# Dense graph attention layer with ELU, residual add and layer normalisation

A Trainium2 kernel in raw Bass, and a series of changes to it. Each change is traced through the code, then its result is given.

The kernel multiplies the inputs by `w_ext` into PSUM, copies `h` and the two attention scores into `y3`, and factors the softmax weight of a pair, up to a factor common to its row, into `max(r, q)` times `f`, with `f` folded into `y3`. For each of four chunks of 1024 rows it runs 32 steps: the scalar engine turns `adj_ring` slots into `mask_ring` (the vector engine does the very first), the vector engine writes masked weights into the eight slots of `p_ring`, and the tensor engine sums them against `y3` into `acc(c)`, which alternates between PSUM banks 0 to 3 and 4 to 7. While one chunk is summed, the vector, Pool and scalar engines normalise the previous one, apply ELU, add `x_sb` and do the layer normalisation. Every order between engines, and every read after write on one engine, is carried by semaphores such as `mask_ready`, `p_ready`, `p_used` and `x_landed`.

## The reference

~~~python
import numpy as np
import jax
import jax.numpy as jnp
def _softmax(x, axis=-1):
    return jax.nn.softmax(x, axis=axis)
def _gelu(x):
    return jax.nn.gelu(x, approximate=True)
def _silu(x):
    return jax.nn.silu(x)
def _sigmoid(x):
    return jax.nn.sigmoid(x)
def _layernorm(x, axis=-1, eps=1e-05):
    m = jnp.mean(x, axis=axis, keepdims=True)
    v = jnp.var(x, axis=axis, keepdims=True)
    return (x - m) / jnp.sqrt(v + eps)
def _scatter_add(tgt, idx, src, axis=0):
    return tgt.at[idx].add(src)
def _segment_sum(src, seg, n):
    return jax.ops.segment_sum(src, seg, n)
kernel_name = 'mk_adj_resnorm_d1_adj_r2_044b35'
def setup_inputs(seed: int=0):
    np.random.seed(seed)
    _w = jnp.asarray
    def _rec_inputs():
        import jax
        import jax.numpy as jnp
        _gk = jax.random.key(seed)
        x = -0.0005207 + 1.001 * jax.random.normal(jax.random.fold_in(_gk, 1), (4096, 128), jnp.float32)
        _a = jax.random.bernoulli(jax.random.fold_in(_gk, 2), 0.00390625, (4096, 4096))
        adj = _a.astype(jnp.int32)
        return (x, adj)
    x, adj = _rec_inputs()
    def _L0_gnn_setup():
        import jax, jax.numpy as jnp
        import numpy as np
        N = 4096
        IN_F = 128
        OUT_F = 128
        ALPHA = 0.2
        NEG_INF = -1000000000000.0
        def _xavier(key, shape, gain=1.414):
            fan_in, fan_out = (shape[0], shape[1])
            bound = gain * np.sqrt(6.0 / (fan_in + fan_out))
            return jax.random.uniform(key, shape, jnp.float32, -bound, bound)
        key = jax.random.key(seed)
        k1, k2, k3, k4 = jax.random.split(key, 4)
        inp = jax.random.normal(k1, (N, IN_F), jnp.float32)
        adj = jax.random.randint(k2, (N, N), 0, 2, jnp.int32)
        W = _xavier(k3, (IN_F, OUT_F))
        a = _xavier(k4, (2 * OUT_F, 1))
        return {'inp': inp, 'adj': adj, 'W': W, 'a': a}
    _L0_gnn_all = _L0_gnn_setup()
    _L0_gnn_in = {k: v for k, v in _L0_gnn_all.items() if k in ('W', 'a')}
    del _L0_gnn_all
    return {'x': x, 'adj': adj, 'L0_gnn_W': _L0_gnn_in['W'], 'L0_gnn_a': _L0_gnn_in['a']}
def reference(x, adj, L0_gnn_W, L0_gnn_a):
    import jax
    import jax.numpy as jnp
    def _L0_gnn_ref(inp, adj, W, a):
        import jax, jax.numpy as jnp
        import numpy as np
        N = 4096
        IN_F = 128
        OUT_F = 128
        ALPHA = 0.2
        NEG_INF = -1000000000000.0
        def _xavier(key, shape, gain=1.414):
            fan_in, fan_out = (shape[0], shape[1])
            bound = gain * np.sqrt(6.0 / (fan_in + fan_out))
            return jax.random.uniform(key, shape, jnp.float32, -bound, bound)
        h = inp @ W
        a1 = a[:OUT_F, 0]
        a2 = a[OUT_F:, 0]
        s1 = h @ a1
        s2 = h @ a2
        e = jax.nn.leaky_relu(s1[:, None] + s2[None, :], negative_slope=ALPHA)
        att = jnp.where(adj > 0, e, NEG_INF)
        att = jax.nn.softmax(att, axis=1)
        h_prime = att @ h
        return jax.nn.elu(h_prime)
    x = _layernorm(x + _L0_gnn_ref(x, adj, L0_gnn_W, L0_gnn_a), axis=-1)
    return x
_drawn_inputs = setup_inputs
def setup_inputs(seed=0):
    import zlib
    import numpy as np
    out = dict(_drawn_inputs(seed))
    spreads = {}
    factors = {}
    for name, (base, spread) in spreads.items():
        noise = np.random.default_rng([zlib.crc32(name.encode()), seed]).standard_normal(out[name].shape)
        drawn = base * np.exp(spread * noise) if base else spread * noise
        out[name] = jnp.asarray(drawn.astype(out[name].dtype))
    for name, factor in factors.items():
        out[name] = (out[name] * factor).astype(out[name].dtype)
    return out
~~~

## The kernel

This version passes the check below.

~~~python
from contextlib import ExitStack
import numpy as np
import concourse.bass as bass
from concourse import mybir
F32 = mybir.dt.float32
BF16 = mybir.dt.bfloat16
I32 = mybir.dt.int32
ALU = mybir.AluOpType
ACT = mybir.ActivationFunctionType
AX = mybir.AxisListType
P = 128
N = 4096
TILES = 8
ROWS = TILES * P
CHUNKS = N // ROWS
STEPS = N // P
PAIR = 2
UNITS = STEPS // PAIR
ADJ_RING = 4
BODY = ADJ_RING
TURNS = UNITS // BODY
MASK_RING = BODY
P_RING = PAIR * BODY
GROUP = 2
GROUPS = TILES // GROUP
GROUPED = 8
WARMING = 9
HSUM_AT = 5
TOTALS_AT = 7
EXP_AT = 1
RESIDUAL_AT, MOMENTS_AT, RESULT_AT = 3, 4, 6
YW = P + 1
HW = P + 2
YS = 132
BANK = 512
SLOT = 256
ALPHA = 0.2
LIFT = 60.0
CUT = float(np.exp(np.float64(LIFT + 1.0)))
STEEP = 1.0e6
EPS = 1e-5
def gat_layer(nc, x_rows, x_cols, packed, adj, out, r_dram):
    with ExitStack() as ctx:
        def sb(name, shape, dt=F32):
            return ctx.enter_context(nc.sbuf_tensor(name, shape, dt))
        def sem(name):
            return ctx.enter_context(nc.semaphore(name))
        xT = sb("xT", [P, N])
        weights = sb("weights", [P, 3 * P + 4])
        wT, a_sb = weights[:, 0:P], weights[:, P:P + 2]
        w_ext, ident = weights[:, P + 2:2 * P + 4], weights[:, 2 * P + 4:3 * P + 4]
        ones_row = sb("ones_row", [1, P])
        ones_sq = sb("ones_sq", [P, P])
        wa = sb("wa", [P, 2])
        wa1_wide = sb("wa1_wide", [P, P])
        halves = sb("halves", [P, N // 2])
        warm = sb("warm", [P, BANK], BF16)
        table_junk = sb("table_junk", [P, 1])
        x_sum_wide = sb("x_sum_wide", [P, P])
        s2 = sb("s2", [P, STEPS])
        s1 = sb("s1", [P, STEPS])
        r_cols = sb("r_cols", [P, STEPS])
        r_turned_sb = sb("r_turned_sb", [STEPS, P])
        part_max = sb("part_max", [P, 1])
        top_one = sb("top_one", [1, 1])
        q_bias = sb("q_bias", [P, 1])
        f_bias = sb("f_bias", [P, 1])
        q = sb("q", [P, STEPS])
        f = sb("f", [P, STEPS])
        r = sb("r", [P, N])
        h_sum = sb("h_sum", [P, P])
        y = sb("y", [P, STEPS * YS])
        adj_ring = sb("adj_ring", [P, ADJ_RING, PAIR, ROWS], I32)
        mask_ring = sb("mask_ring", [P, MASK_RING, PAIR, ROWS], BF16)
        p_ring = sb("p_ring", [P, P_RING, ROWS])
        x_sb = sb("x_sb", [P, 2, ROWS])
        empty = sb("empty", [P, TILES])
        total = sb("total", [P, TILES])
        scale = sb("scale", [P, TILES])
        num = sb("num", [P, ROWS])
        h_new = sb("h_new", [P, ROWS])
        exp_h = sb("exp_h", [P, ROWS])
        part_sum = sb("part_sum", [P, ROWS])
        resid = sb("resid", [P, ROWS])
        stats = sb("stats", [P, TILES, 6])
        moments = sb("moments", [P, TILES, 2])
        eps_col = sb("eps_col", [P, 1])
        sigm_bias = sb("sigm_bias", [P, 1])
        var_eps = sb("var_eps", [P, TILES])
        power = sb("power", [P, TILES])
        rstd = sb("rstd", [P, TILES])
        res = sb("res", [P, 2, ROWS])
        ps = ctx.enter_context(nc.psum_tensor("ps", [P, 8 * BANK], F32))
        def acc(chunk):
            half = (chunk % 2) * 4 * BANK
            return ps[:, half:half + 4 * BANK].rearrange("p (n c) -> p n c", c=SLOT)
        y3 = y[:, :].rearrange("p (t c) -> p t c", c=YS)
        small_bank = ps[:, 3 * BANK:4 * BANK]
        wa_ps = small_bank[:, 0:2]
        top_ps = small_bank[:, 2:3]
        max_ps = small_bank[0:1, P:2 * P]
        s1_ps = ps[:, 0:ROWS]
        r_turned_ps = ps[0:STEPS, 4 * BANK:4 * BANK + P]
        hsum_ps = ps[:, 5 * BANK:5 * BANK + P]
        warm_ps = ps[:, 0:BANK]
        w_landed = sem("w_landed")
        xT_landed = [sem(f"xT_landed{c}") for c in range(CHUNKS)]
        adj_landed = [sem(f"adj_landed{s}") for s in range(ADJ_RING)]
        x_landed = [sem("x_landed0"), sem("x_landed1")]
        stored = [sem("stored0"), sem("stored1")]
        last_stored = sem("last_stored")
        consts_set = sem("consts_set")
        wa_summed = sem("wa_summed")
        wa_copied = sem("wa_copied")
        wa1_spread = sem("wa1_spread")
        xsum_done = sem("xsum_done")
        xsum_spread = sem("xsum_spread")
        s2_copied = sem("s2_copied")
        part_max_done = sem("part_max_done")
        max_turned = sem("max_turned")
        top_found = sem("top_found")
        top_spread = sem("top_spread")
        bias_ready = sem("bias_ready")
        qf_ready = sem("qf_ready")
        s1_summed = sem("s1_summed")
        s1_copied = sem("s1_copied")
        r_cols_raw = sem("r_cols_raw")
        r_cols_cut = sem("r_cols_cut")
        r_turned = sem("r_turned")
        r_rows_ready = sem("r_rows_ready")
        r_stored = sem("r_stored")
        r_landed = sem("r_landed")
        r_raw = sem("r_raw")
        r_ready = sem("r_ready")
        hsum_summed = sem("hsum_summed")
        hsum_copied = sem("hsum_copied")
        h_summed = sem("h_summed")
        h_copied = [sem("h_copied_even"), sem("h_copied_odd")]
        y_first = sem("y_first")
        y_ready = sem("y_ready")
        warm_set = sem("warm_set")
        wa_set = sem("wa_set")
        first_mask = sem("first_mask")
        mask_ready = sem("mask_ready")
        p_ready = sem("p_ready")
        p_used = sem("p_used")
        last_sums = sem("last_sums")
        empty_found = sem("empty_found")
        total_done = sem("total_done")
        scale_ready = sem("scale_ready")
        num_ready = sem("num_ready")
        h_new_ready = sem("h_new_ready")
        exp_ready = sem("exp_ready")
        part_ready = sem("part_ready")
        resid_ready = sem("resid_ready")
        stats_ready = sem("stats_ready")
        moments_ready = sem("moments_ready")
        var_ready = sem("var_ready")
        rstd_ready = sem("rstd_ready")
        res_ready = sem("res_ready")
        last_res_ready = sem("last_res_ready")
        block = ctx.enter_context(nc.Block())
        @block.sync
        def _(sp):
            sp.dma_start(weights[:], packed).then_inc(w_landed, 16)
            for c in range(CHUNKS):
                sp.dma_start(xT[:, c * ROWS:(c + 1) * ROWS], x_cols[:, c * ROWS:(c + 1) * ROWS]).then_inc(xT_landed[c], 16)
            for s in range(ADJ_RING):
                sp.dma_start(adj_ring[:, s], adj[s]).then_inc(adj_landed[s], 16)
            with sp.Fori(1, CHUNKS * TURNS) as turn:
                for s in range(BODY):
                    sp.wait_ge(mask_ready, turn * BODY + (s - ADJ_RING + 1))
                    sp.dma_start(adj_ring[:, s], adj[bass.ds(turn * BODY + s, 1)].rearrange("u p k i -> p (u k) i")
                                 ).then_inc(adj_landed[s], 16)
            for g in range(GROUPS):
                cols = slice(g * GROUP * P, (g + 1) * GROUP * P)
                sp.wait_ge(last_res_ready, g + 1)
                sp.dma_start(out[CHUNKS - 1][:, cols], res[:, (CHUNKS - 1) % 2, cols]).then_inc(last_stored, 16)
            sp.wait_ge(last_stored, 16 * GROUPS)
        @block.gpsimd
        def _(pool):
            for c in range(CHUNKS):
                pool.wait_ge(xT_landed[c], 16)
            width = N // 2
            nc.gpsimd.tensor_tensor(halves[:, 0:width], xT[:, 0:width], xT[:, width:N], ALU.add).then_inc(xsum_done, 1)
            folds = 1
            while width > 1:
                width //= 2
                pool.wait_ge(xsum_done, folds)
                nc.gpsimd.tensor_tensor(halves[:, 0:width], halves[:, 0:width], halves[:, width:2 * width], ALU.add
                                        ).then_inc(xsum_done, 1)
                folds += 1
            pool.wait_ge(xsum_done, folds)
            pool.wait_ge(consts_set, 1)
            nc.gpsimd.tensor_scalar(x_sum_wide[:], ones_sq[:], halves[:, 0:1], None, ALU.mult).then_inc(xsum_spread, 1)
            for c in range(2):
                pool.dma_start(x_sb[:, c], x_rows[c]).then_inc(x_landed[c], 16)
            pool.wait_ge(r_rows_ready, 1)
            pool.dma_start(r_dram, r_turned_sb[:]).then_inc(r_stored, 16)
            pool.wait_ge(r_stored, 16)
            r_line = r_dram.rearrange("t p -> (t p)").unsqueeze(0)
            pool.dma_start(r[:, ROWS:N], r_line[:, ROWS:N].broadcast_to([P, N - ROWS])).then_inc(r_landed, 16)
            pool.wait_ge(qf_ready, 2)
            for c in range(1, CHUNKS):
                t = slice(c * TILES, (c + 1) * TILES)
                pool.wait_ge(h_copied[c % 2], c // 2 + 1)
                if c % 2 == 0:
                    pool.wait_ge(part_max_done, 1)
                nc.gpsimd.tensor_tensor(y3[:, t, 0:P], y3[:, t, 0:P],
                                        f[:, t].unsqueeze(2).broadcast_to([P, TILES, P]), ALU.mult).then_inc(y_ready, 1)
            def rows_of(tensor, tiles):
                return tensor[:, tiles[0] * P:(tiles[-1] + 1) * P]
            def new_h(g, before, tiles):
                t = slice(tiles[0], tiles[-1] + 1)
                pool.wait_ge(scale_ready, g + 1)
                pool.wait_ge(num_ready, g + 1)
                if before:
                    pool.wait_ge(resid_ready, before)
                nc.gpsimd.tensor_tensor(rows_of(h_new, tiles).rearrange("p (n c) -> p n c", c=P),
                                        rows_of(num, tiles).rearrange("p (n c) -> p n c", c=P),
                                        scale[:, t].unsqueeze(2).broadcast_to([P, len(tiles), P]), ALU.mult
                                        ).then_inc(h_new_ready, 1)
            def inverse_deviation(g, before, tiles):
                t = slice(tiles[0], tiles[-1] + 1)
                pool.wait_ge(moments_ready, g + 1)
                nc.gpsimd.tensor_scalar(var_eps[:, t], moments[:, t, 1], EPS, None, ALU.add).then_inc(var_ready, 1)
                pool.wait_ge(var_ready, g + 1)
                if before:
                    pool.wait_ge(res_ready, before)
                nc.gpsimd.tensor_tensor(rstd[:, t], var_eps[:, t], power[:, t], ALU.pow).then_inc(rstd_ready, 1)
            for c in range(CHUNKS - 1):
                new_h(c, c, range(TILES))
                pool.wait_ge(part_ready, c + 1)
                if c + 2 < CHUNKS:
                    pool.dma_start(x_sb[:, c % 2], x_rows[c + 2]).then_inc(x_landed[c % 2], 16)
                inverse_deviation(c, c, range(TILES))
                pool.wait_ge(res_ready, c + 1)
                pool.dma_start(out[c], res[:, c % 2]).then_inc(stored[c % 2], 16)
            groups = [range(g * GROUP, (g + 1) * GROUP) for g in range(GROUPS)]
            for g in range(GROUPS + 1):
                if g < GROUPS:
                    new_h(CHUNKS - 1 + g, CHUNKS - 1, groups[g])
                if g >= 1:
                    inverse_deviation(CHUNKS - 2 + g, CHUNKS - 1, groups[g - 1])
            pool.wait_ge(stored[0], 32)
            pool.wait_ge(stored[1], 16)
        @block.scalar
        def _(act):
            act.wait_ge(consts_set, 1)
            nc.scalar.activation(table_junk[:], eps_col[:], ACT.Exp)
            for c in (1, 3):
                act.wait_ge(h_summed, c + 1)
                nc.scalar.copy(y3[:, c * TILES:(c + 1) * TILES, 0:HW], acc(c)[:, :, 0:HW]).then_inc(h_copied[1], 1)
            act.wait_ge(s2_copied, 1)
            act.wait_ge(bias_ready, 2)
            nc.scalar.activation(f[:], s2[:], ACT.Exp, bias=f_bias[:], scale=ALPHA).then_inc(qf_ready, 1)
            act.wait_ge(s1_summed, 1)
            nc.scalar.activation(r[:, 0:ROWS], s1_ps, ACT.Exp, bias=q_bias[:], scale=-(1.0 - ALPHA)).then_inc(r_raw, 1)
            nc.scalar.activation(q[:], s2[:], ACT.Exp, bias=q_bias[:], scale=1.0 - ALPHA).then_inc(qf_ready, 1)
            act.wait_ge(s1_copied, 1)
            nc.scalar.activation(r_cols[:], s1[:], ACT.Exp, bias=q_bias[:], scale=-(1.0 - ALPHA)).then_inc(r_cols_raw, 1)
            def mask(s, landed, count=1):
                act.wait_ge(adj_landed[s], landed)
                nc.scalar.activation(mask_ring[:, s], adj_ring[:, s], ACT.Sigmoid,
                                     bias=sigm_bias[:], scale=STEEP).then_inc(mask_ready, count)
            def exp_of_h(g, before, tiles):
                cols = slice(tiles[0] * P, (tiles[-1] + 1) * P)
                act.wait_ge(h_new_ready, g + 1)
                if before:
                    act.wait_ge(part_ready, before)
                nc.scalar.activation(exp_h[:, cols], h_new[:, cols], ACT.Exp).then_inc(exp_ready, 1)
            for c in range(CHUNKS):
                for s in range(BODY):
                    unit = c * UNITS + s
                    if unit == 0:
                        act.wait_ge(first_mask, 1)
                        continue
                    if unit >= MASK_RING:
                        act.wait_ge(p_ready, PAIR * (unit - MASK_RING + 1))
                    mask(s, 16 * (c * TURNS + 1), 2 if unit == 1 else 1)
                def turn_of_masks(turn, exp_of=None):
                    for s in range(BODY):
                        act.wait_ge(p_ready, turn * (PAIR * BODY) + PAIR * (s - MASK_RING + 1))
                        mask(s, turn * 16 + 16)
                        if exp_of is not None and s == EXP_AT:
                            exp_of_h(exp_of, exp_of, range(TILES))
                if c >= 1:
                    turn_of_masks(c * TURNS + 1, c - 1)
                with act.Fori(c * TURNS + (2 if c >= 1 else 1), (c + 1) * TURNS) as turn:
                    turn_of_masks(turn)
            nc.scalar.activation(table_junk[:], eps_col[:], ACT.Exp)
            for g in range(GROUPS):
                exp_of_h(CHUNKS - 1 + g, CHUNKS - 1, range(g * GROUP, (g + 1) * GROUP))
        @block.vector
        def _(dve):
            nc.vector.memset(warm[:], 0.0).then_inc(warm_set, 1)
            nc.vector.memset(ones_row[:], 1.0)
            nc.vector.memset(power[:], -0.5)
            nc.vector.memset(ones_sq[:], 1.0)
            nc.vector.memset(sigm_bias[:], -0.5 * STEEP)
            nc.vector.memset(eps_col[:], EPS).then_inc(consts_set, 1)
            dve.wait_ge(wa_summed, 1)
            nc.vector.tensor_copy(wa[:], wa_ps).then_inc(wa_copied, 1)
            dve.wait_ge(wa_copied, 1)
            dve.wait_ge(consts_set, 1)
            nc.vector.tensor_copy(w_ext[:, P:HW], wa[:]).then_inc(wa_set, 1)
            nc.vector.tensor_scalar(wa1_wide[:], ones_sq[:], wa[:, 1:2], None, ALU.mult).then_inc(wa1_spread, 1)
            for c in (0, 2):
                dve.wait_ge(h_summed, c + 1)
                nc.vector.tensor_copy(y3[:, c * TILES:(c + 1) * TILES, 0:HW], acc(c)[:, :, 0:HW]).then_inc(h_copied[0], 1)
            dve.wait_ge(adj_landed[0], 16)
            nc.vector.tensor_scalar(mask_ring[:, 0], adj_ring[:, 0], 0.0, None, ALU.is_gt).then_inc(first_mask, 1)
            dve.wait_ge(h_copied[0], 2)
            dve.wait_ge(h_copied[1], 2)
            nc.vector.tensor_copy(s2[:], y3[:, :, P]).then_inc(s2_copied, 1)
            nc.vector.tensor_copy(s1[:], y3[:, :, YW]).then_inc(s1_copied, 1)
            dve.wait_ge(s2_copied, 1)
            nc.vector.reduce_max(part_max[:], s2[:], AX.X).then_inc(part_max_done, 1)
            dve.wait_ge(max_turned, 1)
            nc.vector.reduce_max(top_one[:], max_ps, AX.X).then_inc(top_found, 1)
            dve.wait_ge(top_spread, 1)
            nc.vector.tensor_scalar(q_bias[:], top_ps, -(1.0 - ALPHA), LIFT, ALU.mult, ALU.add).then_inc(bias_ready, 1)
            nc.vector.tensor_scalar(f_bias[:], top_ps, -ALPHA, None, ALU.mult).then_inc(bias_ready, 1)
            dve.wait_ge(qf_ready, 1)
            nc.vector.tensor_tensor(y3[:, 0:TILES, 0:P], y3[:, 0:TILES, 0:P],
                                    f[:, 0:TILES].unsqueeze(2).broadcast_to([P, TILES, P]), ALU.mult).then_inc(y_first, 1)
            nc.vector.tensor_copy(y3[:, :, P], f[:]).then_inc(y_first, 1)
            dve.wait_ge(r_raw, 1)
            nc.vector.tensor_scalar(r[:, 0:ROWS], r[:, 0:ROWS], CUT, None, ALU.min).then_inc(r_ready, 1)
            dve.wait_ge(r_cols_raw, 1)
            nc.vector.tensor_scalar(r_cols[:], r_cols[:], CUT, None, ALU.min).then_inc(r_cols_cut, 1)
            def weigh(rows, k, q_col):
                m = mask_ring[:, (k // PAIR) % MASK_RING, k % PAIR]
                nc.vector.scalar_tensor_tensor(p_ring[:, k % P_RING], rows, q_col, m, ALU.max, ALU.mult).then_inc(p_ready, 1)
            def totals(c, g, before, tiles):
                a = acc(c)
                t = slice(tiles[0], tiles[-1] + 1)
                nc.vector.tensor_scalar(empty[:, t], a[:, t, P], 0.0, None, ALU.is_equal).then_inc(empty_found, 1)
                dve.wait_ge(empty_found, g + 1)
                nc.vector.scalar_tensor_tensor(total[:, t], empty[:, t], float(N), a[:, t, P], ALU.mult, ALU.add
                                               ).then_inc(total_done, 1)
                dve.wait_ge(total_done, g + 1)
                nc.vector.reciprocal(scale[:, t], total[:, t]).then_inc(scale_ready, 1)
                dve.wait_ge(hsum_copied, 1)
                if before:
                    dve.wait_ge(h_new_ready, before)
                for n in tiles:
                    u = nc.vector.scalar_tensor_tensor(num[:, n * P:(n + 1) * P], h_sum[:], empty[:, n:n + 1], a[:, n, 0:P],
                                                       ALU.mult, ALU.add)
                u.then_inc(num_ready, 1)
            def residual(g, c, tiles):
                cols = slice(tiles[0] * P, (tiles[-1] + 1) * P)
                dve.wait_ge(exp_ready, g + 1)
                dve.wait_ge(x_landed[c % 2], 16 * (c // 2 + 1))
                nc.vector.scalar_tensor_tensor(part_sum[:, cols], exp_h[:, cols], 1.0, x_sb[:, c % 2, cols], ALU.min, ALU.add
                                               ).then_inc(part_ready, 1)
                dve.wait_ge(part_ready, g + 1)
                nc.vector.scalar_tensor_tensor(resid[:, cols], h_new[:, cols], 0.0, part_sum[:, cols], ALU.max, ALU.add
                                               ).then_inc(resid_ready, 1)
            def row_moments(g, tiles):
                dve.wait_ge(resid_ready, g + 1)
                for n in tiles:
                    u = nc.vector.bn_stats(stats[:, n], resid[:, n * P:(n + 1) * P])
                u.then_inc(stats_ready, 1)
                dve.wait_ge(stats_ready, g + 1)
                for n in tiles:
                    u = nc.vector.bn_aggr(moments[:, n], stats[:, n])
                u.then_inc(moments_ready, 1)
            def normalise(c, tiles):
                for n in tiles:
                    cols = slice(n * P, (n + 1) * P)
                    u = nc.vector.tensor_scalar(res[:, c % 2, cols], resid[:, cols], moments[:, n, 0:1], rstd[:, n:n + 1],
                                                ALU.subtract, ALU.mult)
                return u
            for c in range(CHUNKS):
                rows = r[:, c * ROWS:(c + 1) * ROWS]
                if c == 1:
                    dve.wait_ge(r_landed, 16)
                if c == 0:
                    dve.wait_ge(r_ready, 1)
                    dve.wait_ge(qf_ready, 2)
                for k in range(PAIR * BODY):
                    step = c * STEPS + k
                    if step == 0:
                        dve.wait_ge(first_mask, 1)
                    elif step % PAIR == 0:
                        dve.wait_ge(mask_ready, step // PAIR + 1)
                    if step >= P_RING:
                        dve.wait_ge(p_used, step - P_RING + 1)
                    weigh(rows, k, q[:, k:k + 1])
                    if step == 1:
                        dve.wait_ge(r_turned, 1)
                        nc.vector.tensor_copy(r_turned_sb[:], r_turned_ps).then_inc(r_rows_ready, 1)
                    if c == 0 and k == 7:
                        dve.wait_ge(hsum_summed, 1)
                        nc.vector.tensor_copy(h_sum[:], hsum_ps).then_inc(hsum_copied, 1)
                    if c >= 1 and k == TOTALS_AT:
                        dve.wait_ge(p_used, c * STEPS)
                        totals(c - 1, c - 1, c - 1, range(TILES))
                def turn_of_steps(turn, between):
                    for k in range(PAIR * BODY):
                        if k % PAIR == 0:
                            dve.wait_ge(mask_ready, turn * BODY + (c * UNITS + k // PAIR + 1))
                        dve.wait_ge(p_used, turn * (PAIR * BODY) + (c * STEPS + k - P_RING + 1))
                        weigh(rows, k, q[:, bass.ds(turn * (PAIR * BODY) + k, 1)])
                        if between:
                            between(k)
                def last_stages(k):
                    if k == RESIDUAL_AT:
                        residual(c - 1, c - 1, range(TILES))
                    if k == MOMENTS_AT:
                        row_moments(c - 1, range(TILES))
                    if k == RESULT_AT:
                        dve.wait_ge(rstd_ready, c)
                        if c - 1 >= 2:
                            dve.wait_ge(stored[(c - 1) % 2], 16 * ((c - 1) // 2))
                        normalise(c - 1, range(TILES)).then_inc(res_ready, 1)
                if c >= 1:
                    turn_of_steps(1, last_stages)
                with dve.Fori(2 if c >= 1 else 1, TURNS) as turn:
                    turn_of_steps(turn, None)
            c = CHUNKS - 1
            groups = [range(g * GROUP, (g + 1) * GROUP) for g in range(GROUPS)]
            for g in range(GROUPS + 2):
                if g < GROUPS:
                    dve.wait_ge(last_sums, g + 1)
                    totals(c, c + g, c, groups[g])
                if 1 <= g <= GROUPS:
                    residual(c + g - 1, c, groups[g - 1])
                    row_moments(c + g - 1, groups[g - 1])
                if g >= 2:
                    dve.wait_ge(rstd_ready, c + g - 1)
                    if g == 2:
                        dve.wait_ge(stored[c % 2], 16)
                    normalise(c, groups[g - 2]).then_inc(last_res_ready, 1)
        @block.tensor
        def _(pe):
            pe.wait_ge(warm_set, 1)
            for _ in range(WARMING):
                nc.tensor.matmul(warm_ps, warm[:, 0:P], warm[:], start=True, stop=True)
            pe.wait_ge(w_landed, 16)
            nc.tensor.matmul(wa_ps, wT, a_sb, start=True, stop=True).then_inc(wa_summed, 1)
            for _ in range(2):
                nc.tensor.matmul(warm_ps, warm[:, 0:P], warm[:], start=True, stop=True)
            pe.wait_ge(wa_set, 1)
            for c in range(CHUNKS):
                pe.wait_ge(xT_landed[c], 16)
                if c >= 2:
                    pe.wait_ge(h_copied[c % 2], 1)
                for n in range(TILES):
                    t = c * TILES + n
                    m = nc.tensor.matmul(acc(c)[:, n, 0:HW], xT[:, t * P:(t + 1) * P], w_ext, start=True, stop=True)
                m.then_inc(h_summed, 1)
            pe.wait_ge(wa1_spread, 1)
            pe.wait_ge(h_copied[0], 2)
            for half in range(ROWS // BANK):
                cols = slice(half * BANK, (half + 1) * BANK)
                m = nc.tensor.matmul(s1_ps[:, cols], wa1_wide[:], xT[:, cols], start=True, stop=True)
            m.then_inc(s1_summed, 1)
            pe.wait_ge(part_max_done, 1)
            nc.tensor.transpose(max_ps, part_max[:], ident).then_inc(max_turned, 1)
            pe.wait_ge(consts_set, 1)
            pe.wait_ge(top_found, 1)
            nc.tensor.matmul(top_ps, ones_row[:], top_one[:], start=True, stop=True).then_inc(top_spread, 1)
            pe.wait_ge(r_cols_cut, 1)
            nc.tensor.transpose(r_turned_ps, r_cols[:], ident).then_inc(r_turned, 1)
            def add_up(c, k, tiles, y_tile, first):
                for n in tiles:
                    m = nc.tensor.matmul(acc(c)[:, n, 0:YW], p_ring[:, k % P_RING, n * P:(n + 1) * P], y_tile,
                                         start=(first and n % 2 == 0), stop=True, skip_group_check=True)
                return m
            for c in range(CHUNKS):
                if c == 1:
                    pe.wait_ge(hsum_copied, 1)
                if c >= 2:
                    pe.wait_ge(num_ready, c - 1)
                for k in range(PAIR * BODY):
                    if c == 0 and k == 0:
                        pe.wait_ge(y_first, 2)
                        pe.wait_ge(bias_ready, 2)
                        pe.wait_ge(r_raw, 1)
                    pe.wait_ge(p_ready, c * STEPS + k + 1)
                    add_up(c, k, range(TILES), y3[:, k, 0:YW], k == 0).then_inc(p_used, 1)
                    if c == 0 and k == HSUM_AT:
                        pe.wait_ge(xsum_spread, 1)
                        nc.tensor.matmul(hsum_ps, x_sum_wide[:], w_ext[:, 0:P], start=True, stop=True
                                         ).then_inc(hsum_summed, 1)
                if c == 0:
                    pe.wait_ge(y_ready, CHUNKS - 1)
                turns = TURNS - 1 if c == CHUNKS - 1 else TURNS
                with pe.Fori(1, turns) as turn:
                    for k in range(PAIR * BODY):
                        pe.wait_ge(p_ready, turn * (PAIR * BODY) + (c * STEPS + k + 1))
                        add_up(c, k, range(TILES), y[:, bass.ds(turn * (PAIR * BODY * YS) + k * YS, YW)], False
                               ).then_inc(p_used, 1)
            c = CHUNKS - 1
            for k in range(STEPS - PAIR * BODY, STEPS - GROUPED):
                pe.wait_ge(p_ready, c * STEPS + k + 1)
                add_up(c, k, range(TILES), y3[:, k, 0:YW], False).then_inc(p_used, 1)
            for g in range(GROUPS):
                for k in range(STEPS - GROUPED, STEPS):
                    if g == 0:
                        pe.wait_ge(p_ready, c * STEPS + k + 1)
                    m = add_up(c, k, range(g * GROUP, (g + 1) * GROUP), y3[:, k, 0:YW], False)
                m.then_inc(last_sums, 1)
def kernel(x, adj, L0_gnn_W, L0_gnn_a):
    import concourse.bacc as bacc
    from concourse.bass_utils import run_bass_kernel_spmd
    x, adj, W, a = (np.asarray(v) for v in (x, adj, L0_gnn_W, L0_gnn_a))
    v = adj.reshape(CHUNKS, P, TILES, CHUNKS, P, TILES // PAIR, PAIR)
    v = np.ascontiguousarray(v.transpose(0, 3, 5, 4, 6, 2, 1)).reshape(CHUNKS * UNITS, P, PAIR, ROWS)
    arrays = {
        "x_rows": x.reshape(CHUNKS, P, ROWS),
        "x_cols": np.ascontiguousarray(x.reshape(CHUNKS, P, TILES, P).transpose(3, 0, 2, 1)).reshape(P, N),
        "packed": np.concatenate([W.T, a.reshape(2, P)[::-1].T, W, np.zeros((P, 2), np.float32), np.eye(P, dtype=np.float32)], axis=1),
        "adj": v,
    }
    nc = bacc.Bacc("TRN2", target_bir_lowering=False, num_devices=1)
    aps = [nc.dram_tensor(n, list(v.shape), mybir.dt.from_np(v.dtype), kind="ExternalInput").ap() for n, v in arrays.items()]
    out = nc.dram_tensor("out", [CHUNKS, P, ROWS], F32, kind="ExternalOutput").ap()
    r_dram = nc.dram_tensor("r_dram", [STEPS, P], F32, kind="Internal").ap()
    gat_layer(nc, *aps, out, r_dram)
    result = run_bass_kernel_spmd(nc, [arrays], core_ids=[0])
    return result.results[0]["out"].reshape(N, P)
~~~

## The check

Each version is built for the chip and then run in the instruction-level simulator with its race detector on. The run must end, and the outputs must be finite and agree with the reference within bounds. A version can fail by a data race (a PSUM bank conflict among them), a semaphore race, a deadlock, NaN or inf, wrong values, a read of memory that it has not written, or a refusal by the build. The simulator fills memory that was never written with NaN and refuses most reads of bytes that still belong to an earlier tile.

## Change 1, to the kernel above

~~~diff
--- before.py
+++ after.py
@@ -12,6 +12,7 @@
 N = 4096
 TILES = 8
 ROWS = TILES * P
+HALF = ROWS // 2
 CHUNKS = N // ROWS
 STEPS = N // P
 PAIR = 2
@@ -143,6 +144,7 @@
         first_mask = sem("first_mask")
         mask_ready = sem("mask_ready")
         p_ready = sem("p_ready")
+        half_ready = sem("half_ready")
         p_used = sem("p_used")
         last_sums = sem("last_sums")
         empty_found = sem("empty_found")
@@ -254,9 +256,11 @@
             act.wait_ge(s2_copied, 1)
             act.wait_ge(bias_ready, 2)
             nc.scalar.activation(f[:], s2[:], ACT.Exp, bias=f_bias[:], scale=ALPHA).then_inc(qf_ready, 1)
+            nc.scalar.activation(q[:], s2[:], ACT.Exp, bias=q_bias[:], scale=1.0 - ALPHA).then_inc(qf_ready, 1)
             act.wait_ge(s1_summed, 1)
-            nc.scalar.activation(r[:, 0:ROWS], s1_ps, ACT.Exp, bias=q_bias[:], scale=-(1.0 - ALPHA)).then_inc(r_raw, 1)
-            nc.scalar.activation(q[:], s2[:], ACT.Exp, bias=q_bias[:], scale=1.0 - ALPHA).then_inc(qf_ready, 1)
+            for half in range(2):
+                cols = slice(half * HALF, (half + 1) * HALF)
+                nc.scalar.activation(r[:, cols], s1_ps[:, cols], ACT.Exp, bias=q_bias[:], scale=-(1.0 - ALPHA)).then_inc(r_raw, 1)
             act.wait_ge(s1_copied, 1)
             nc.scalar.activation(r_cols[:], s1[:], ACT.Exp, bias=q_bias[:], scale=-(1.0 - ALPHA)).then_inc(r_cols_raw, 1)
             def mask(s, landed, count=1):
@@ -321,17 +325,28 @@
             dve.wait_ge(top_spread, 1)
             nc.vector.tensor_scalar(q_bias[:], top_ps, -(1.0 - ALPHA), LIFT, ALU.mult, ALU.add).then_inc(bias_ready, 1)
             nc.vector.tensor_scalar(f_bias[:], top_ps, -ALPHA, None, ALU.mult).then_inc(bias_ready, 1)
-            dve.wait_ge(qf_ready, 1)
-            nc.vector.tensor_tensor(y3[:, 0:TILES, 0:P], y3[:, 0:TILES, 0:P],
-                                    f[:, 0:TILES].unsqueeze(2).broadcast_to([P, TILES, P]), ALU.mult).then_inc(y_first, 1)
-            nc.vector.tensor_copy(y3[:, :, P], f[:]).then_inc(y_first, 1)
-            dve.wait_ge(r_raw, 1)
-            nc.vector.tensor_scalar(r[:, 0:ROWS], r[:, 0:ROWS], CUT, None, ALU.min).then_inc(r_ready, 1)
-            dve.wait_ge(r_cols_raw, 1)
-            nc.vector.tensor_scalar(r_cols[:], r_cols[:], CUT, None, ALU.min).then_inc(r_cols_cut, 1)
             def weigh(rows, k, q_col):
                 m = mask_ring[:, (k // PAIR) % MASK_RING, k % PAIR]
                 nc.vector.scalar_tensor_tensor(p_ring[:, k % P_RING], rows, q_col, m, ALU.max, ALU.mult).then_inc(p_ready, 1)
+            def first_y(tiles):
+                nc.vector.tensor_tensor(y3[:, tiles, 0:P], y3[:, tiles, 0:P],
+                                        f[:, tiles].unsqueeze(2).broadcast_to([P, tiles.stop - tiles.start, P]), ALU.mult
+                                        ).then_inc(y_first, 1)
+            dve.wait_ge(s1_copied, 1)
+            dve.wait_ge(qf_ready, 2)
+            nc.vector.tensor_copy(y3[:, :, P], f[:]).then_inc(y_first, 1)
+            first_y(slice(0, 1))
+            dve.wait_ge(first_mask, 1)
+            for half in range(2):
+                cols = slice(half * HALF, (half + 1) * HALF)
+                dve.wait_ge(r_raw, half + 1)
+                nc.vector.tensor_scalar(r[:, cols], r[:, cols], CUT, None, ALU.min).then_inc(r_ready, 1)
+                dve.wait_ge(r_ready, half + 1)
+                nc.vector.scalar_tensor_tensor(p_ring[:, 0, cols], r[:, cols], q[:, 0:1], mask_ring[:, 0, 0, cols],
+                                               ALU.max, ALU.mult).then_inc((half_ready, p_ready)[half], 1)
+            first_y(slice(1, TILES))
+            dve.wait_ge(r_cols_raw, 1)
+            nc.vector.tensor_scalar(r_cols[:], r_cols[:], CUT, None, ALU.min).then_inc(r_cols_cut, 1)
             def totals(c, g, before, tiles):
                 a = acc(c)
                 t = slice(tiles[0], tiles[-1] + 1)
@@ -376,14 +391,11 @@
                 rows = r[:, c * ROWS:(c + 1) * ROWS]
                 if c == 1:
                     dve.wait_ge(r_landed, 16)
-                if c == 0:
-                    dve.wait_ge(r_ready, 1)
-                    dve.wait_ge(qf_ready, 2)
                 for k in range(PAIR * BODY):
                     step = c * STEPS + k
                     if step == 0:
-                        dve.wait_ge(first_mask, 1)
-                    elif step % PAIR == 0:
+                        continue
+                    if step % PAIR == 0:
                         dve.wait_ge(mask_ready, step // PAIR + 1)
                     if step >= P_RING:
                         dve.wait_ge(p_used, step - P_RING + 1)
@@ -391,9 +403,6 @@
                     if step == 1:
                         dve.wait_ge(r_turned, 1)
                         nc.vector.tensor_copy(r_turned_sb[:], r_turned_ps).then_inc(r_rows_ready, 1)
-                    if c == 0 and k == 7:
-                        dve.wait_ge(hsum_summed, 1)
-                        nc.vector.tensor_copy(h_sum[:], hsum_ps).then_inc(hsum_copied, 1)
                     if c >= 1 and k == TOTALS_AT:
                         dve.wait_ge(p_used, c * STEPS)
                         totals(c - 1, c - 1, c - 1, range(TILES))
@@ -419,6 +428,9 @@
                     turn_of_steps(1, last_stages)
                 with dve.Fori(2 if c >= 1 else 1, TURNS) as turn:
                     turn_of_steps(turn, None)
+                if c == 0:
+                    dve.wait_ge(hsum_summed, 1)
+                    nc.vector.tensor_copy(h_sum[:], hsum_ps).then_inc(hsum_copied, 1)
             c = CHUNKS - 1
             groups = [range(g * GROUP, (g + 1) * GROUP) for g in range(GROUPS)]
             for g in range(GROUPS + 2):
@@ -475,12 +487,18 @@
                 if c >= 2:
                     pe.wait_ge(num_ready, c - 1)
                 for k in range(PAIR * BODY):
+                    tiles = range(TILES)
                     if c == 0 and k == 0:
                         pe.wait_ge(y_first, 2)
                         pe.wait_ge(bias_ready, 2)
-                        pe.wait_ge(r_raw, 1)
+                        pe.wait_ge(r_raw, 2)
+                        pe.wait_ge(half_ready, 1)
+                        add_up(c, k, range(TILES // 2), y3[:, k, 0:YW], True)
+                        tiles = range(TILES // 2, TILES)
+                    if c == 0 and k == 1:
+                        pe.wait_ge(y_first, 3)
                     pe.wait_ge(p_ready, c * STEPS + k + 1)
-                    add_up(c, k, range(TILES), y3[:, k, 0:YW], k == 0).then_inc(p_used, 1)
+                    add_up(c, k, tiles, y3[:, k, 0:YW], k == 0).then_inc(p_used, 1)
                     if c == 0 and k == HSUM_AT:
                         pe.wait_ge(xsum_spread, 1)
                         nc.tensor.matmul(hsum_ps, x_sum_wide[:], w_ext[:, 0:P], start=True, stop=True
~~~

Chunk 0's first row exponentials, clamp and step-0 weighting are split into halves signalled by `half_ready` and `p_ready`, and the `h_sum` copy moves after chunk 0's loop. Two things are to be checked: whether each step-0 matmul starts only once its half of `p_ring` is written and `s1_ps` is fully read, and whether `hsum_ps` is copied before chunk 1's sums write its bank.

The vector loop writes slot 0 of `p_ring` twice: columns 0 to 511 raise `half_ready` to 1, columns 512 to 1023 raise `p_ready` to 1. The tensor engine waits for `half_ready` 1 before tiles 0 to 3, which read columns 0 to 511, and for `p_ready` 1 before tiles 4 to 7. `s1_ps` fills banks 0 and 1, where tiles 0 to 3 of `acc(0)` land. Each of its two scalar reads adds 1 to `r_raw`, and `pe.wait_ge(r_raw, 2)` stands before the first matmul. `y_first` at 2 covers the `f` column and `y3` tile 0; step 1 waits for 3. The `continue` keeps one `p_ready` increment per step.

The `hsum_ps` matmul writes bank 5 at chunk 0's step 5. Chunk 1's sums use banks 4 to 7, behind `pe.wait_ge(hsum_copied, 1)`, and the copy after the vector loop is what raises that count. To reach it the vector engine needs `p_used` at 24 (step 31 - 8 + 1), supplied by chunk 0 alone, so no circle closes and the copy precedes every chunk 1 write.

Verdict: it passes the check.

Result: the version passed the check.

## Change 2, on top of change 1

~~~diff
--- before.py
+++ after.py
@@ -195,21 +195,20 @@
             pool.wait_ge(xsum_done, folds)
             pool.wait_ge(consts_set, 1)
             nc.gpsimd.tensor_scalar(x_sum_wide[:], ones_sq[:], halves[:, 0:1], None, ALU.mult).then_inc(xsum_spread, 1)
-            for c in range(2):
-                pool.dma_start(x_sb[:, c], x_rows[c]).then_inc(x_landed[c], 16)
             pool.wait_ge(r_rows_ready, 1)
             pool.dma_start(r_dram, r_turned_sb[:]).then_inc(r_stored, 16)
-            pool.wait_ge(r_stored, 16)
-            r_line = r_dram.rearrange("t p -> (t p)").unsqueeze(0)
-            pool.dma_start(r[:, ROWS:N], r_line[:, ROWS:N].broadcast_to([P, N - ROWS])).then_inc(r_landed, 16)
             pool.wait_ge(qf_ready, 2)
             for c in range(1, CHUNKS):
                 t = slice(c * TILES, (c + 1) * TILES)
                 pool.wait_ge(h_copied[c % 2], c // 2 + 1)
-                if c % 2 == 0:
-                    pool.wait_ge(part_max_done, 1)
                 nc.gpsimd.tensor_tensor(y3[:, t, 0:P], y3[:, t, 0:P],
                                         f[:, t].unsqueeze(2).broadcast_to([P, TILES, P]), ALU.mult).then_inc(y_ready, 1)
+                if c == 1:
+                    pool.wait_ge(r_stored, 16)
+                    r_line = r_dram.rearrange("t p -> (t p)").unsqueeze(0)
+                    pool.dma_start(r[:, ROWS:N], r_line[:, ROWS:N].broadcast_to([P, N - ROWS])).then_inc(r_landed, 16)
+            for c in range(2):
+                pool.dma_start(x_sb[:, c], x_rows[c]).then_inc(x_landed[c], 16)
             def rows_of(tensor, tiles):
                 return tensor[:, tiles[0] * P:(tiles[-1] + 1) * P]
             def new_h(g, before, tiles):
~~~

On the Pool queue, the `r` broadcast moves behind the first `y3` scaling and the first `x_sb` loads behind all three, and the `part_max_done` wait is dropped. Two things are to be checked: whether `qf_ready` and `h_copied` alone order the in-place scaling of `y3` after its other accesses, and whether `r_landed` and `x_landed` can be reached without a circular wait.

Pool scales columns 0 to 127 of `y3` tiles 8 to 31. The copies that write them raise `h_copied`, and `c // 2 + 1` asks for exactly the right counts: `h_copied[1]` 1, `h_copied[0]` 2, `h_copied[1]` 2. The vector engine's `s2` and `s1` reads and its `f` write touch columns 128 and 129. Matmuls from step 8 wait for `y_ready` 3. `qf_ready` 2 follows `bias_ready` 2, which follows `top_spread`, `top_found`, `max_turned` and `part_max_done` in turn, so the dropped wait is implied.

`r_rows_ready` is raised at vector step 1, which needs `first_mask` and the `r_turned` transpose issued before chunk 0. `xsum_spread`, wanted at step 5, stands ahead of it on the Pool queue. Steps 0 to 7 use `y3` tiles that the vector engine scales. Past `r_rows_ready`, Pool therefore needs `r_stored`, `qf_ready` and `h_copied` alone to get through the `y3` loop, and `y_ready` reaches 3 and `r_landed` 16 before anything Pool needs depends on them. Each first `x_sb` load gives its `x_landed` exactly 16, and the reload of slot 0 waits for `part_ready` 1, after chunk 0's read.

Verdict: it passes the check.

Result: the version passed the check.

## Change 3, on top of change 2

~~~diff
--- before.py
+++ after.py
@@ -195,6 +195,8 @@
             pool.wait_ge(xsum_done, folds)
             pool.wait_ge(consts_set, 1)
             nc.gpsimd.tensor_scalar(x_sum_wide[:], ones_sq[:], halves[:, 0:1], None, ALU.mult).then_inc(xsum_spread, 1)
+            for c in range(2):
+                pool.dma_start(x_sb[:, c], x_rows[c]).then_inc(x_landed[c], 16)
             pool.wait_ge(r_rows_ready, 1)
             pool.dma_start(r_dram, r_turned_sb[:]).then_inc(r_stored, 16)
             pool.wait_ge(qf_ready, 2)
~~~

Loads of `x_rows[0]` and `x_rows[1]` into `x_sb` are issued before the `r_rows_ready` wait, in addition to those after the `y3` scaling loop. Two things are to be checked: whether each `x_landed` count that `residual` awaits implies that its own chunk has landed, and whether no load writes a slot of `x_sb` while `residual` reads it or another load fills it.

`residual` waits for `x_landed[c % 2]` at `16 * (c // 2 + 1)`: 16 for chunks 0 and 1, 32 for chunks 2 and 3. Each slot of `x_sb` is now loaded twice before the first `new_h`, and each load adds 16. The load before `r_rows_ready` alone brings `x_landed[0]` to 16. The load after the `y3` loop writes the same slot and takes the count to 32.

Chunk 0's `residual` reads `x_sb[:, 0]` once the count is 16, which leaves the second load free to be still writing. Its other wait, `exp_ready` 1, leads back through `h_new_ready` to a Pool instruction queued behind that `dma_start`; this shows the DMA issued, not landed. The write and the read are unordered, a data race on `x_sb`.

Both loads carry `x_rows[0]`, so this overlap alone would leave chunk 0's values intact on a chip. The counts do harm later: chunk 2 waits for 32, which is reached without `x_rows[2]`, whose load brings 48, so stale rows may be added. That read comes two chunks after chunk 0's.

Verdict: it fails with a data race.

Result: the version failed with a data race.

~~~text
RaceCondition: Single-core race (core 0)
READ(x_sb) without proper synchronization with prior op WRITE(x_sb) that updates x_landed0 to 32, but this READ only waited on x_landed0 >= 16. The prior op is SDMA packets on SWDGE queue 0 (qPoolDynamic) engines 0,1,2,3,4,5,6,7,8,9,10,11,12,13,14,15 (#4 on engine 0).
Prior Instruction I-160 :  PL DMACopy out=[dt.float32@x_sb_set:[[2048, 128], [1, 1024]]] in=[dt.float32@x_rows_set:[[1024, 128], [1, 1024]]] queue=qPoolDynamic mode=Copy oob_is_err=True cce_op=AluOpType.bypass single_packet=False ant_dge_precooked=False  update:S[x_landed0]+=16
[cut]
~~~

## Change 4, to the kernel above

~~~diff
--- before.py
+++ after.py
@@ -376,9 +376,6 @@
                 rows = r[:, c * ROWS:(c + 1) * ROWS]
                 if c == 1:
                     dve.wait_ge(r_landed, 16)
-                if c == 0:
-                    dve.wait_ge(r_ready, 1)
-                    dve.wait_ge(qf_ready, 2)
                 for k in range(PAIR * BODY):
                     step = c * STEPS + k
                     if step == 0:
~~~

The vector engine's waits on `r_ready` and `qf_ready` before chunk 0's first `weigh` are removed. Two things are to be checked: whether the clamp of `r[:, 0:ROWS]` is ordered before the `weigh` that reads it on the same engine, and whether the remaining `r_cols_raw` wait implies that the scalar engine has finished writing `q`.

The vector queue clamps `r[:, 0:ROWS]`, raising `r_ready` to 1, then waits for `r_cols_raw`, clamps `r_cols`, waits for `first_mask` and runs chunk 0's first `weigh`, whose `rows` are those same 1024 columns. `first_mask` was raised by the mask instruction, well before the clamp. `r_cols_raw` comes from the scalar engine, whose own waits include `bias_ready` 2 and `s1_copied` 1. The newest vector instruction these imply is the one writing `f_bias`, which also precedes the clamp.

The Trainium skill's "VectorE: DVE Perf Modes" page says that queue order does not make a read after write on this engine safe. The `weigh` reads `r` with the clamp's write unordered before it. That page also measured the stale read gone with one intervening instruction, and the `r_cols` clamp is one, so the check's ordering rule is broken here without harm shown for a chip.

`q` is written by a scalar activation queued ahead of the one raising `r_cols_raw`. That queue is strict FIFO, so the remaining wait covers `q`. The clamp and `weigh` pair is the data race.

Verdict: it fails with a data race.

Result: the version failed with a data race.

~~~text
RaceCondition: Single-core race (core 0)
READ(r) without proper synchronization with prior op WRITE(r) which is DVE instruction #21, but this READ is only synchronized with DVE instructions through #18.
Prior Instruction I-510 : DVE TensorScalarPtr wait:S[r_raw]>=1 out=[dt.float32@r_set:[[4096, 128], [1, 1024]]] in=[dt.float32@r_set:[[4096, 128], [1, 1024]], 310429793570192000000000000] op0=AluOpType.min reverse0=False op1=AluOpType.bypass reverse1=False apply_transpose=False is_tensor_scalar_addr=False is_scalar_tensor_tensor=False is_tensor_tensor_scan=False negate_second_output=False  update:S[r_ready]++1
[cut]
~~~

## Change 5, on top of change 2

~~~diff
--- before.py
+++ after.py
@@ -486,18 +486,12 @@
                 if c >= 2:
                     pe.wait_ge(num_ready, c - 1)
                 for k in range(PAIR * BODY):
-                    tiles = range(TILES)
                     if c == 0 and k == 0:
                         pe.wait_ge(y_first, 2)
                         pe.wait_ge(bias_ready, 2)
-                        pe.wait_ge(r_raw, 2)
-                        pe.wait_ge(half_ready, 1)
-                        add_up(c, k, range(TILES // 2), y3[:, k, 0:YW], True)
-                        tiles = range(TILES // 2, TILES)
-                    if c == 0 and k == 1:
-                        pe.wait_ge(y_first, 3)
+                        pe.wait_ge(r_raw, 1)
                     pe.wait_ge(p_ready, c * STEPS + k + 1)
-                    add_up(c, k, tiles, y3[:, k, 0:YW], k == 0).then_inc(p_used, 1)
+                    add_up(c, k, range(TILES), y3[:, k, 0:YW], k == 0).then_inc(p_used, 1)
                     if c == 0 and k == HSUM_AT:
                         pe.wait_ge(xsum_spread, 1)
                         nc.tensor.matmul(hsum_ps, x_sum_wide[:], w_ext[:, 0:P], start=True, stop=True
~~~

The tensor engine's chunk-0 step 0 becomes one group of eight matmuls again, waiting for `r_raw` at 1 and no longer for `half_ready`, and step 1 no longer waits for the third `y_first`. Two things are to be checked: whether `p_ready` at 1 implies that both halves of `p_ring` slot 0 are written and `s1_ps` is fully read, and whether `y3` tiles 1 to 7 are scaled before their matmuls.

On the vector queue the write of `p_ring[:, 0, cols]` for columns 0 to 511 comes first and the one for columns 512 to 1023 second; the second raises `p_ready` to 1. The Trainium skill's "PSUM — Partial Sum Buffer" page calls the VectorE queue strict FIFO, so `p_ready` 1 stands for both halves without `half_ready`. The second write also waited for `r_ready` 2, from a clamp that waited for `r_raw` 2. Both scalar reads of `s1_ps` in banks 0 and 1 are therefore over before any of the eight matmuls, although `pe.wait_ge(r_raw, 1)` names only one. `start` falls on tiles 0, 2, 4 and 6, once per bank, and `p_used` still rises once per step.

`first_y(slice(1, TILES))` scales `y3` tiles 1 to 7 and stands on the vector queue ahead of the `r_cols` clamp that raises `r_cols_cut`. The tensor engine waits for `r_cols_cut` 1 before its transpose, which precedes chunk 0 altogether. Tile 0 and the `f` column are covered by `y_first` 2, so step 1 onwards reads scaled tiles.

Verdict: it passes the check.

Result: the version passed the check.
